# A change to a kernel

A Trainium2 kernel in raw Bass. Each change is traced through the code before it is run; then its result is given, and at the end why.

## The inputs

From the reference program:

~~~python
kernel_name = 'mk_conv_preact_d2_conv_nchw384_r2_940166'
~~~

The reference program's inputs, by name, type and shape:

~~~text
x: float32 [32, 192, 56, 56]
L0_conv_weight: float32 [192, 1, 31, 31]
L0_conv_bias_term: float32 [192]
L1_conv_weight_coord: float32 [1, 4, 2]
L1_conv_radius: float32 [1, 4, 1, 1]
L1_conv_weights: float32 [1, 192, 4]
~~~

## The kernel

This version passes the check below. Parts that the changes do not touch are left out, as marked.

~~~python
from contextlib import ExitStack
import concourse.bass as bass
from concourse import mybir
ALU = mybir.AluOpType
ACT = mybir.ActivationFunctionType
AX_X = mybir.AxisListType.X
F32 = mybir.dt.float32
F32R = mybir.dt.float32r
P = 128
B, C, H, W = 32, 192, 56, 56
GROUPS = 32
CG = C // GROUPS
BANDS = 4
HB = 16
HB_LAST = H - (BANDS - 1) * HB
RUN = HB * W
HALF = RUN // 2
HALVES = H * W // HALF
M = 2 * H
JW = W // 2
N = JW * B
BANK = 512
JH = JW // 2
WP = W + 4
JE = JH + 1
N_D = JE * B
JQ = JH // 2
JZ = JQ + 1
N_HALVED = 3 * JZ
N_OP = {1: (2 * JE + N_HALVED) * B, 2: 3 * N_D}
AT_EVEN = 0
AT_D = JE + 1
AT_D2 = AT_D + 2 * JE
AT_MEMBERS = AT_D2 + 2 * JZ
AT_ODD = AT_MEMBERS + JZ + 1
N_T = AT_ODD + JE + 1
CP = 96
CT = C // CP
K1, K2 = 31, 11
POINTS = 4
EPS = 1e-5
X_RING = 4
P_RING = 2
T_RING = 2
I_RING = 1
AHEAD = 2
FIRST, SECOND = 1, 2
F_PLACES = 2
PLACES = [0, N_OP[1], 2 * N_OP[1]]
N_PLACES = 2 * N_OP[1] + N_OP[2]
PATTERN = [x for c in range(CG) for x in ((FIRST, c), (SECOND, (c - 2) % CG))]
SLOTS = len(PATTERN)
FIRST_SLOTS = [s for s in range(SLOTS) if PATTERN[s][0] == FIRST]
SECOND_SLOTS = [s for s in range(SLOTS) if PATTERN[s][0] == SECOND]
LATE_SLOTS = [s for s in SECOND_SLOTS if PATTERN[s][1] >= CG - 2]
NORM_STEPS = 15
class Filter:
    def __init__(self, K, first_pair):
        self.K = K
        self.pad = K // 2
# ... lines 61 to 69 left out
        self.L = self.D + self.sums
        self.cell = 4
        self.slab = H * self.cell
        self.block = self.L * self.slab
        self.windows = []
        for q in range(BANDS):
            first, last = HB * q, min(H, HB * q + HB) - 1
            self.windows.append((max(0, first - self.pad), min(H - 1, last + self.pad) + 1))
        self.margin = HB - 1
        self.period = (K + self.margin) * self.cell
        self.padded = self.L * self.period + self.margin * self.cell
    def taps(self, parity_in, parity_out):
        rest = parity_in - parity_out + self.offset + self.pad
        column = rest % 2
        return column, (column - rest) // 2 - self.d0, len(range(column, self.K, 2))
    def products(self):
# ... lines 86 to 93 left out
        pairs_of_taps = range(self.halved)
        return [
            (0, 0, 2 * JE + 2 * JZ, -1, JZ, JQ, [(n, first_halved + n) for n in pairs_of_taps]),
            (3, 0, 2 * JE, -1, JZ, JQ, [(n, first_sum + 2 * n) for n in pairs_of_taps]),
            (3, JQ, 2 * JE + JZ, -1, JZ, JQ, [(n, first_sum + 2 * n + 1) for n in pairs_of_taps]),
            (1, 0, 0, -3, JE, JH, [(m, 2 * m) for m in taps]),
            (2, 0, JE, -3, JE, JH, [(m, 2 * m + 1) for m in taps]),
        ]
def slots(i):
    if not isinstance(i, int) or 2 <= i < GROUPS:
        return list(range(SLOTS))
    return [s for s in range(SLOTS) if 0 <= channel(i, s)[1] < GROUPS]
def channel(i, s):
    conv, c = PATTERN[s]
    return conv, (i if conv == FIRST else i - 2 if s in LATE_SLOTS else i - 1), c
def job(i, s):
    if isinstance(i, int) and not 2 <= i < GROUPS:
        return sum(len(slots(k)) for k in range(i)) + slots(i).index(s)
    return i * SLOTS + (s + CG - 2 - SLOTS)
def ring(i, s, size):
    return job(i if isinstance(i, int) else 2, s) % size
def first_ordinal(i, s):
    return i * CG + PATTERN[s][1]
LAST_SHORT = 8
def place(i, s):
    if isinstance(i, int) and i >= GROUPS:
        return PLACES[(job(i, s) - (GROUPS * SLOTS - LAST_SHORT)) % 3]
    return PLACES[PATTERN[s][1] % F_PLACES] if PATTERN[s][0] == FIRST else PLACES[F_PLACES]
def place_free(i, s):
    if isinstance(i, int) and i >= GROUPS:
        return job(i, s) - 2
    conv, n = PATTERN[s][0], job(i, s)
    if conv == FIRST:
        if isinstance(i, int) and i < 2:
            firsts = [(a, b) for a in range(2) for b in slots(a) if PATTERN[b][0] == FIRST]
            at = firsts.index((i, s)) - F_PLACES
            return job(*firsts[at]) + 1 if at >= 0 else 0
        return n - 3
    return n - 1
def later(i, s, k):
    here = slots(i)
    at = here.index(s) + k
    while at >= len(here):
        at -= len(here)
        i = i + 1
        here = slots(i)
        if not here:
            return None
    return i, here[at]
def earlier(i, s):
    here = slots(i)
    if s != here[0]:
        return i, here[here.index(s) - 1]
    if isinstance(i, int) and i == 0:
        return None
    return i - 1, slots(i - 1)[-1]
MEASURED = {0: [0, 1], 1: [2], 4: [3], 6: [4, 5]}
MEASURED_SECOND_GROUP = {6: [0, 1, 2], 8: [3, 4, 5]}
NORM1_SLOT = 8
LAST_FIRST = FIRST_SLOTS[-1]
def on_gpsimd(i):
    return not isinstance(i, int) or i >= 2
def norm2_group(i, s):
    if not isinstance(i, int):
        return i - 1 if s == 2 else None
    if i == 1:
        return 0 if s == 0 else None
    if i == GROUPS - 1 and s == SLOTS - 1:
        return i
    return i - 1 if 2 <= i < GROUPS and s == 2 else None
def norm_ordinal(conv, g):
    if conv == FIRST:
        return 0 if isinstance(g, int) and g == 0 else g * 2 - 1
    return norm2_ordinal(g)
def norm2_ordinal(i):
    return 2 * GROUPS - 1 if isinstance(i, int) and i == GROUPS - 1 else i * 2 + 2
def positive(value):
    return not isinstance(value, int) or value > 0
def conv_norm_kernel(nc, x, weight1, bias, coord, radius, weight2, out):
    f1, f2 = Filter(K1, -1), Filter(K2, 0)
    with ExitStack() as ctx:
        def sb(name, shape, dt=F32):
            return ctx.enter_context(nc.sbuf_tensor(name, shape, dt))
        def sem(name):
            return ctx.enter_context(nc.semaphore(name))
        raw = sb("raw", [P, X_RING, CG * RUN])
        images = sb("images", [P, I_RING, HB * WP])
        xt = sb("xt", [P, N_T * B])
        x_hi = sb("x_hi", [P, N_PLACES], F32R)
        x_lo = sb("x_lo", [P, N_PLACES], F32R)
        yt = sb("yt", [P, N])
        p2 = yt[:, 0:JH * B]
        gathered = yt[0:B, JH * B:JH * B + HALVES * CG * 6]
        toep1 = sb("toep1", [P, T_RING, f1.block], F32R)
        toep2 = sb("toep2", [P, T_RING, f2.block], F32R)
        bias_all = sb("bias_all", [P, C])
        part1 = sb("part1", [P, 2, CG, 6])
        part2 = sb("part2", [P, 2, CG, 6])
        norm1 = sb("norm1", [P, 2])
        norm2 = sb("norm2", [P, 2])
        small = sb("small", [B, 8])
        wait_carrier = sb("wait_carrier", [1, 1])
        w2_src = sb("w2_src", [CP, CT, POINTS])
        coord_all = sb("coord_all", [CP, POINTS * 2])
        radius_all = sb("radius_all", [CP, POINTS])
        radius_inverse = sb("radius_inverse", [CP, POINTS])
        acc = ctx.enter_context(nc.psum_tensor("acc", [P, P_RING, 4, BANK], F32))
        padded1 = nc.dram_tensor("padded1", [C, 2, f1.padded], F32)
        padded2 = nc.dram_tensor("padded2", [C, 2, f2.padded], F32)
        x0_landed = [sem(f"x0_landed{k}") for k in range(CG // 2)]
        x_landed = sem("x_landed")
        w_landed = sem("w_landed")
        w_later_landed = sem("w_later_landed")
        bias_landed = sem("bias_landed")
        params_landed = sem("params_landed")
        toep1_landed = [sem(f"toep1_landed{k}") for k in range(T_RING)]
        toep2_landed = [sem(f"toep2_landed{k}") for k in range(T_RING)]
        bufs_zeroed = sem("bufs_zeroed")
        area2_zeroed = sem("area2_zeroed")
        area1_zeroed = sem("area1_zeroed")
        sums_ready = sem("sums_ready")
        untapped_cleared = sem("untapped_cleared")
        acc_zeroed = sem("acc_zeroed")
        last_band_zeroed = sem("last_band_zeroed")
        toep_zeroed = sem("toep_zeroed")
        taps_chain = sem("taps_chain")
        radius_inverted = sem("radius_inverted")
        taps_laid = sem("taps_laid")
        w_hi_ready = sem("w_hi_ready")
        w_lo_ready = sem("w_lo_ready")
        padded_stored = sem("padded_stored")
        parts1_ready = sem("parts1_ready")
        parts2_ready = sem("parts2_ready")
        norm_chain = sem("norm_chain")
        var_ready = sem("var_ready")
        std_ready = sem("std_ready")
        xn_ready = sem("xn_ready")
        xt_ready = sem("xt_ready")
        xd_inner_ready = sem("xd_inner_ready")
        xd_ready = sem("xd_ready")
        hi_inner_ready = sem("hi_inner_ready")
        hi_ready = sem("hi_ready")
        lo_inner_ready = sem("lo_inner_ready")
        lo_ready = sem("lo_ready")
        p2_done = sem("p2_done")
        conv_done = sem("conv_done")
        u_done = sem("u_done")
        p2_copied = sem("p2_copied")
# ... lines 242 to 248 left out
        spare = raw[0:CP, 1:X_RING, :].rearrange("p g n -> p (g n)")
        W1_FIRST = 2 * f1.padded
        AREAS = [[0, f1.padded],
                 [W1_FIRST + K1 * K1 + k * f2.padded for k in range(4)],
                 [2 * CG * RUN, 2 * CG * RUN]]
        WORK_START = [W1_FIRST + K1 * K1, AREAS[1][3] + f2.padded, CG * RUN]
        WORKS = [2, 2, 1]
        w1_first = spare[:, W1_FIRST:W1_FIRST + K1 * K1]
        def piece(start, size):
            return spare[:, start:start + size]
        w1_later = piece(CG * RUN + f1.K * 2 * (f1.D + f1.sums), K1 * K1)
        assert CG * RUN + f1.K * 2 * (f1.D + f1.sums) + K1 * K1 <= 2 * CG * RUN
        assert AREAS[2][0] + f1.padded <= (X_RING - 1) * CG * RUN
        TEMPS = WORK_START[0] + 2 * f1.K * 2 * (f1.D + f1.sums)
        lin = piece(TEMPS, 2 * K2).rearrange("p (a k) -> p a k", a=2)
# ... lines 264 to 272 left out
        STAGES = [[(f1, 0, 0), (f1, 0, 1)],
                  [(f2, 0, 0), (f2, 0, 1), (f2, 1, 0), (f2, 1, 1)],
                  [(f1, 1, 0), (f1, 1, 1)]]
        BEFORE = [0, 2, 6, 8]
        def sums_done(k, u):
            units = [f for stage in STAGES for f, _, _ in stage][:BEFORE[k] + u + 1]
            return sum(f.sum_steps for f in units)
        def scratch(k, u):
            f = STAGES[k][0][0]
            return WORK_START[k] + (u % WORKS[k]) * (f.K * 2 * (f.D + f.sums))
        def work(k, u):
            f = STAGES[k][0][0]
            start = scratch(k, u)
            assert start + f.K * 2 * (f.D + f.sums) <= (X_RING - 1) * CG * RUN
            return spare[:, start:start + f.K * 2 * f.D].rearrange("p (k o d) -> p k o d", o=2, d=f.D)
        def work_sums(k, u):
            f = STAGES[k][0][0]
            start = scratch(k, u) + f.K * 2 * f.D
            return spare[:, start:start + f.K * 2 * f.sums].rearrange("p (k o d) -> p k o d", o=2, d=f.sums)
        def add_halved(k, u, engine):
            f = STAGES[k][u][0]
            sums = work_sums(k, u)
            return engine.tensor_tensor(sums[:, :, :, f.D // 2:], sums[:, :, :, 0:f.D // 2:2],
                                        sums[:, :, :, 1:f.D // 2:2], ALU.add)
        def padded(k, u):
            f = STAGES[k][0][0]
            return spare[:, AREAS[k][u]:AREAS[k][u] + f.padded]
        def padded_rows(k, u, part):
            f = STAGES[k][0][0]
            rows = padded(k, u)[:, 0:f.L * f.period].rearrange("p (m r o e) -> p e r o m", m=f.L, o=2, e=2)
            return rows[:, part, f.margin:f.margin + f.K, :, :]
        def margins(k, u):
            f = STAGES[k][0][0]
            rows = padded(k, u)[:, 0:f.L * f.period].rearrange("p (m n) -> p m n", m=f.L)
            return rows[:, :, 0:f.margin * f.cell], padded(k, u)[:, f.L * f.period:]
        def untapped(k, u):
            f, _, e = STAGES[k][u]
            places = []
            for o in range(2):
                _, first, count = f.taps(e, o)
                places += [work(k, u)[:, :, o, d:d + 1] for d in range(f.D) if not first <= d < first + count]
            return places
        BUFS_ZEROED = 3 + 2 * I_RING + sum(len(margins(0, u)) + len(untapped(0, u)) for u in range(len(STAGES[0])))
        def pairs(tile):
            return tile.rearrange("p (j b) -> p j b", b=B)
        def image(k):
            return images[:, k, :].rearrange("p (h w) -> p h w", w=WP)
        def xt_view(start, dims):
            return bass.AP(xt, start * B, [[N_T * B, P]] + dims)
        def transposed():
            return xt_view(AT_ODD, [[B, JE], [(AT_EVEN + 1 - AT_ODD) * B, 2], [1, B]])
        def shifted_even():
            return xt_view(AT_EVEN, [[B, 2], [1, N_D]])
        def repeated_odd():
            return xt_view(AT_ODD, [[0, 2], [1, N_D]])
        def differences_held():
            return xt_view(AT_D, [[N_D, 2], [1, N_D]])
        def differences_of_halves():
            members, evens = [2 * B, JZ], [1, B]
            return (xt_view(AT_D2, [[JZ * B, 2], [1, JZ * B]]),
                    xt_view(AT_ODD - 1, [[2 * B, 2], members, evens]), xt_view(AT_ODD, [[0, 2], members, evens]))
        def members():
            return xt[:, AT_MEMBERS * B:(AT_MEMBERS + JZ) * B], xt_view(AT_ODD, [[2 * B, JZ], [1, B]])
        def inner_operand(i, s, tile):
            if PATTERN[s][0] == FIRST:
                start, size, at = AT_D2, N_HALVED * B, place(i, s) + 2 * N_D
            else:
                start, size, at = AT_EVEN + 1, N_D, place(i, s)
            return xt[:, start * B:start * B + size], tile[:, at:at + size]
        def outer_operand(i, s, tile):
            at = place(i, s) + (0 if PATTERN[s][0] == FIRST else N_D)
            return xt[:, AT_D * B:AT_D * B + 2 * N_D], tile[:, at:at + 2 * N_D]
        def sums_view(i, s):
            return acc[:, ring(i, s, P_RING), 3, 0:JH * B].rearrange("p (s i b) -> p s i b", s=2, b=B)
        def p2_common():
            return bass.AP(yt, B, [[N, P], [0, 2], [2 * B, JQ], [1, B]])
        def p2_odd():
            return bass.AP(yt, B, [[N, P], [2 * B, JQ], [1, B]])
        def p2_by_parity():
            return bass.AP(yt, 0, [[N, P], [B, 2], [2 * B, JQ], [1, B]])
        def outer(i, s):
            return acc[:, ring(i, s, P_RING), 1:3, 0:JH * B]
        def raw_rows(g, c):
            return raw_channel(g, c).rearrange("p (h w) -> p h w", w=W)
        def raw_channel(g, c):
            return raw[:, g % X_RING, c * RUN:(c + 1) * RUN]
        def band_rows(q):
            return HB if q < BANDS - 1 else HB_LAST
        def raw_band(g, q, c0, c1):
            return raw[B * q:B * q + B, g % X_RING, c0 * RUN:c1 * RUN].rearrange(
                "p (c n) -> p c n", n=RUN)[:, :, 0:band_rows(q) * W]
        def dram_band(images, g, q, c0, c1):
            return images[:, g, c0:c1, q * RUN:q * RUN + band_rows(q) * W]
        def blocks(tile):
            return tile.rearrange("p h (j e) -> p j h e", e=2)
        block = ctx.enter_context(nc.Block())
        @block.sync
        def _(sp):
            def load_x(g):
                for q in range(BANDS):
                    sp.dma_start(raw_band(g, q, 0, CG), dram_band(x_dram, g, q, 0, CG)).then_inc(x_landed, 16)
            def load_toeplitz(m, place, f, padded, toep, landed):
                for q in range(BANDS):
                    (lo, hi), rows = f.windows[q], band_rows(q)
                    first = HB - rows
                    for e in range(2):
                        src = bass.AP(padded, m * (2 * f.padded) + e * f.padded + (lo - HB * q + f.pad + first) * f.cell,
                                      [[f.cell, rows], [f.period, f.L], [1, (hi - lo) * f.cell]])
                        slabs = toep[2 * (HB * q + first) + e:2 * HB * (q + 1):2, place, :].rearrange(
                            "p (k n) -> p k n", n=f.slab)
                        sp.dma_start(slabs[:, :, lo * f.cell:hi * f.cell].bitcast(F32), src).then_inc(landed[place], 16)
            def load_toeplitz1(m, place):
                load_toeplitz(m, place, f1, padded1, toep1, toep1_landed)
            def load_toeplitz2(m, place):
                load_toeplitz(m, place, f2, padded2, toep2, toep2_landed)
            def store(g, c0, c1):
                for q in range(BANDS):
                    sp.dma_start(dram_band(out_dram, g, q, c0, c1), raw_band(g, q, c0, c1)).then_inc(out_stored, 16)
            for c in range(0, CG, 2):
                for q in range(BANDS):
                    sp.dma_start(raw_band(0, q, c, c + 2), dram_band(x_dram, 0, q, c, c + 2)).then_inc(x0_landed[c // 2], 16)
            sp.dma_start(bias_all[:], bias.rearrange("(o c) -> o c", o=1).to_broadcast([P, C])).then_inc(bias_landed, 16)
            issued = [0]
            def store_filters(k, first=0, last=CP, units=None):
                units = units or range(len(STAGES[k]))
                sp.wait_ge(w_lo_ready, 2 * (BEFORE[k] + units[-1] + 1))
                for u in units:
                    f, t, e = STAGES[k][u]
                    target = padded1 if f is f1 else padded2
                    sp.dma_start(target[t * CP + first:t * CP + last, e, :], padded(k, u)[first:last, :]
                                 ).then_inc(padded_stored, 16)
                    issued[0] += 1
            def filters_stored():
                sp.wait_ge(padded_stored, 16 * issued[0])
            store_filters(0, 0, CG)
            filters_stored()
            sp.wait_ge(toep_zeroed, 1)
            for m in range(T_RING):
                load_toeplitz1(m, m)
            store_filters(0, CG, CP // 2)
            def filters_and_first_loads(k):
                if k == 1:
                    store_filters(0, CP // 2, CP)
                if k == 2:
                    filters_stored()
                    load_x(1)
                    sp.dma_start(w1_later, weight1[CP:2 * CP].rearrange("p o h w -> p (o h w)")).then_inc(w_later_landed, 16)
                if k == 3:
                    store_filters(1)
                if k == 4:
                    filters_stored()
                    sp.wait_ge(toep_zeroed, 2)
                    for m in range(T_RING):
                        load_toeplitz2(m, m)
                if k == 5:
                    store_filters(2, units=[0])
                if k == 8:
                    sp.wait_ge(w_lo_ready, 2 * BEFORE[3])
                    sp.wait_ge(x_landed, 16 * BANDS)
                    load_x(2)
                    store_filters(2, 0, CP // 2, units=[1])
                if k == 9:
                    store_filters(2, CP // 2, CP, units=[1])
            def next_toeplitz(i, s):
                conv, g, c = channel(i, s)
                m = g * CG + (c + T_RING)
                if not isinstance(m, int) or m < C:
                    (load_toeplitz1 if conv == FIRST else load_toeplitz2)(m, c % T_RING)
            def iteration(i):
                for s in slots(i):
                    n = job(i, s)
                    if positive(n):
                        sp.wait_ge(conv_done, n)
                        next_toeplitz(*earlier(i, s))
                    if isinstance(i, int) and i < 2:
                        filters_and_first_loads(n)
                    if s == 5 and not (isinstance(i, int) and i < 2):
                        sp.wait_ge(residual_added, job(i, 3) + 1)
                        store(i - 2, CG // 2, CG)
                    if s == 7 and not (isinstance(i, int) and (i == 0 or i + 2 >= GROUPS)):
                        if positive(i - 1):
                            sp.wait_ge(out_stored, (i - 1) * (16 * BANDS * 2))
                        sp.wait_ge(x_landed, (i + 1) * (16 * BANDS))
                        if isinstance(i, int) and i == 1:
                            filters_stored()
                        load_x(i + 2)
                    if s == SLOTS - 1:
                        sp.wait_ge(residual_added, job(i, 9) + 1)
                        store(i - 1, 0, CG // 2)
            iteration(0)
            iteration(1)
            with sp.Fori(2, GROUPS - 2) as i:
                iteration(i)
            for k in range(GROUPS - 2, GROUPS + 2):
                iteration(k)
            for c in range(CG // 2, CG):
                sp.wait_ge(residual_added, SLOTS * GROUPS - (CG - 1 - c))
                store(GROUPS - 1, c, c + 1)
            sp.wait_ge(out_stored, 16 * BANDS * (2 * GROUPS + CG // 2 - 1))
        @block.gpsimd
        def _(pool):
            def zero_last_band(g0, g1):
                missing = raw[B * (BANDS - 1):P, g0:g1].rearrange("p g (c n) -> p (g c) n", n=RUN)[:, :, HALF:RUN]
                nc.gpsimd.memset(missing, 0.0).then_inc(last_band_zeroed, 1)
            steps = [0]
            def step(ins):
                steps[0] += 1
                ins.then_inc(taps_chain, 1)
                pool.wait_ge(taps_chain, steps[0])
            def taps_11x11():
                for k in range(K2):
                    at = -1.0 + 2.0 * k / (K2 - 1)
                    nc.gpsimd.memset(lin[:, 0, k:k + 1], at)
                    step(nc.gpsimd.memset(lin[:, 1, K2 - 1 - k:K2 - k], at))
                pool.wait_ge(radius_inverted, 1)
                for p in range(POINTS):
                    for axis in range(2):
                        step(nc.gpsimd.tensor_scalar(dist_raw[:, axis, :], lin[:, axis, :],
                                                     coord_all[:, 2 * p + axis:2 * p + axis + 1], None, ALU.subtract))
                    step(nc.gpsimd.tensor_scalar(dist_part[:], dist_raw[:], 0.0, 2.0, ALU.max, ALU.mult))
                    step(nc.gpsimd.tensor_tensor(dist[:], dist_part[:], dist_raw[:], ALU.subtract))
# ... lines 494 to 528 left out
            def clear(k, zeroed):
                cleared = [x for u in range(len(set(AREAS[k]))) for x in margins(k, u)]
                cleared += [x for u in range(WORKS[k]) for x in untapped(k, u)]
                for x in cleared[:-1]:
                    nc.gpsimd.memset(x, 0.0)
                nc.gpsimd.memset(cleared[-1], 0.0).then_inc(zeroed, 1)
                pool.wait_ge(zeroed, 1)
            nc.gpsimd.memset(toep1[:].bitcast(F32), 0.0).then_inc(toep_zeroed, 1)
            pool.wait_ge(toep_zeroed, 1)
            zero_last_band(0, 1)
# ... lines 539 to 550 left out
            def differences(i, s):
                n = job(i, s)
                pool.wait_ge(xt_ready, n + 1)
                if PATTERN[s][0] == FIRST:
                    nc.gpsimd.tensor_tensor(*differences_of_halves(), ALU.subtract)
                    nc.gpsimd.tensor_copy(*members()).then_inc(xd_inner_ready, 1)
                    nc.gpsimd.tensor_tensor(differences_held(), shifted_even(), repeated_odd(), ALU.subtract
                                            ).then_inc(xd_ready, 1)
                else:
                    nc.gpsimd.tensor_tensor(differences_held(), repeated_odd(), shifted_even(), ALU.subtract
                                            ).then_inc(xd_ready, 1)
            def iteration(i):
                for s in slots(i):
                    differences(i, s)
# ... lines 565 to 569 left out
        def _(act):
            def normalise(i, s):
                n = job(i, s)
                conv, g, c = channel(i, s)
                norm = norm1 if conv == FIRST else norm2
                if c == 0:
                    act.wait_ge(norm_chain, (norm_ordinal(conv, g) + 1) * NORM_STEPS)
                if positive(n + 1 - I_RING):
                    act.wait_ge(xt_ready, n + 1 - I_RING)
                nc.scalar.activation(image(ring(i, s, I_RING))[:, :, 1:1 + W], raw_rows(g, c), ACT.Identity,
                                     bias=norm[:, 0:1], scale=norm[:, 1:2]).then_inc(xn_ready, 1)
            def high(i, s):
                n = job(i, s)
                if PATTERN[s][0] == FIRST:
                    act.wait_ge(xd_inner_ready, first_ordinal(i, s) + 1)
                else:
                    act.wait_ge(xt_ready, n + 1)
                free = place_free(i, s)
                if positive(free):
                    act.wait_ge(conv_done, free)
                source, high_part = inner_operand(i, s, x_hi)
                nc.scalar.activation(high_part, source, ACT.Copy).then_inc(hi_inner_ready, 1)
                act.wait_ge(xd_ready, n + 1)
                source, high_part = outer_operand(i, s, x_hi)
                nc.scalar.activation(high_part, source, ACT.Copy).then_inc(hi_ready, 1)
            def copy_p2(i, s):
                n = job(i, s)
                conv, g, c = channel(i, s)
                act.wait_ge(p2_done, n + 1)
                if positive(n):
                    act.wait_ge(residual_added, n)
                if conv == FIRST:
                    nc.scalar.activation(p2_odd(), pairs(acc[:, ring(i, s, P_RING), 0, 0:JQ * B]), ACT.Identity, bias=bias_all[:, bass.ds(g * CG + c, 1)]
                                         ).then_inc(p2_copied, 1)
                else:
                    nc.scalar.activation(p2, acc[:, ring(i, s, P_RING), 0, 0:JH * B], ACT.Copy).then_inc(p2_copied, 1)
            def root(f):
                act.wait_ge(var_ready, f + 1)
                nc.scalar.activation(small[:, 5:6], small[:, 4:5], ACT.Sqrt).then_inc(std_ready, 1)
            def lay_taps(k, u):
                f, t, e = STAGES[k][u]
                if u >= WORKS[k]:
                    act.wait_ge(w_lo_ready, 2 * (BEFORE[k] + u - WORKS[k] + 1))
                source = (taps2[:, t, :] if f is f2 else w1_later if t else w1_first)
                taps = source.rearrange("p (h w) -> p h w", w=f.K)
                for o in range(2):
                    column, first, count = f.taps(e, o)
                    nc.scalar.activation(work(k, u)[:, :, o, first:first + count],
                                         taps[:, ::-1, column:column + 2 * count - 1:2], ACT.Copy).then_inc(taps_laid, 1)
            def high_taps(k, u):
                f, done = STAGES[k][u][0], BEFORE[k] + u
                act.wait_ge(taps_laid, 2 * (done + 1))
                if WORKS[k] == 1 and u == 1:
                    act.wait_ge(untapped_cleared, len(untapped(k, 1)))
                    act.wait_ge(padded_stored, 16 * 11)
                nc.scalar.activation(padded_rows(k, u, 0).bitcast(F32R)[:, :, :, 0:f.D], work(k, u), ACT.Copy
                                     ).then_inc(w_hi_ready, 1)
            def high_sums(k, u):
                f, done = STAGES[k][u][0], BEFORE[k] + u
                act.wait_ge(sums_ready, sums_done(k, u))
                nc.scalar.activation(padded_rows(k, u, 0).bitcast(F32R)[:, :, :, f.D:f.L], work_sums(k, u), ACT.Copy
                                     ).then_inc(w_hi_ready, 1)
            act.dma_start(w1_first, weight1[0:CP].rearrange("p o h w -> p (o h w)")).then_inc(w_landed, 16)
            act.dma_start(w2_src[:], weight2.rearrange("o (t p) n -> p t (o n)", p=CP)).then_inc(params_landed, 16)
            act.dma_start(coord_all[:], coord.rearrange("o n e -> o (n e)").to_broadcast([CP, POINTS * 2])).then_inc(params_landed, 16)
            act.dma_start(radius_all[:], radius.rearrange("o n a b -> o (n a b)").to_broadcast([CP, POINTS])).then_inc(params_landed, 16)
            act.wait_ge(w_landed, 16)
            act.wait_ge(bufs_zeroed, BUFS_ZEROED)
            lay_taps(0, 0)
            lay_taps(0, 1)
# ... lines 640 to 643 left out
            root(0)
            act.wait_ge(last_band_zeroed, 1)
            for s in slots(0)[:AHEAD]:
                normalise(0, s)
                high(0, s)
            normalise(*later(0, 0, AHEAD))
            act.wait_ge(bias_landed, 16)
            def filter_share(n):
                if n == 1:
                    act.wait_ge(area2_zeroed, 1)
                    for u in range(2):
                        lay_taps(1, u)
                    for u in range(2):
                        high_taps(1, u)
                        high_sums(1, u)
                if n == 2:
                    for u in range(2, 4):
                        lay_taps(1, u)
                    for u in range(2, 4):
                        high_taps(1, u)
                        high_sums(1, u)
                if n == 4:
                    act.wait_ge(area1_zeroed, 1)
                    act.wait_ge(w_later_landed, 16)
                    lay_taps(2, 0)
                    high_taps(2, 0)
                    high_sums(2, 0)
                if n == 5:
                    lay_taps(2, 1)
                if n == 6:
                    high_taps(2, 1)
                    high_sums(2, 1)
            def iteration(i):
                peeled = isinstance(i, int)
                for s in slots(i):
                    after, then = later(i, s, AHEAD), later(i, s, AHEAD + 1)
                    group2 = norm2_group(i, s)
                    copy_first = PATTERN[s][0] == SECOND or on_gpsimd(i)
                    if copy_first:
                        copy_p2(i, s)
                    if after and not on_gpsimd(i):
                        high(*after)
                    if s == NORM1_SLOT and not (peeled and (i == 0 or i >= GROUPS - 1)):
                        root(i * 2 + 1)
                    if group2 is not None:
                        root(norm2_ordinal(group2))
                    if after and on_gpsimd(i):
                        high(*after)
                    if not copy_first:
                        copy_p2(i, s)
                    if peeled and i == 0 and job(i, s) == CG - 1 - AHEAD:
                        root(1)
                    if then:
                        normalise(*then)
                    if peeled and i < 2:
                        filter_share(job(i, s))
            iteration(0)
            iteration(1)
            with act.Fori(2, GROUPS - 1) as i:
                iteration(i)
            for k in range(GROUPS - 1, GROUPS + 2):
                iteration(k)
        @block.vector
        def _(dve):
            done = [0]
            def link(ins):
                done[0] += 1
                ins.then_inc(norm_chain, 1)
            def normalisation_begins(f, g, parts, parts_ready, added):
                done[0] = 0
                def settle():
                    dve.wait_ge(norm_chain, f * NORM_STEPS + done[0])
                dve.wait_ge(parts_ready, (g + 1) * (2 * CG))
                nc.vector.memset(small[:, 1:2], 0.0)
                if positive(added):
                    dve.wait_ge(residual_added, added)
                for q in range(BANDS):
                    held = min(2, HALVES - 2 * q)
                    link(nc.vector.tensor_copy(gathered[:, q * 2 * CG * 6:(q * 2 + held) * CG * 6],
# ... lines 723 to 726 left out
                dve.wait_ge(norm_chain, f * NORM_STEPS + done[0])
                nc.vector.tensor_scalar(small[:, 4:5], small[:, 3:4], EPS, None, ALU.add).then_inc(var_ready, 1)
            def normalisation_ends(f, norm, normalised=None):
                def settle():
                    dve.wait_ge(norm_chain, f * NORM_STEPS + done[0])
# ... lines 732 to 749 left out
                assert done[0] == NORM_STEPS
            def normalisation(f, g, parts, parts_ready, norm, added, normalised=None):
                normalisation_begins(f, g, parts, parts_ready, added)
                normalisation_ends(f, norm, normalised)
            def statistics(parts, parts_ready, g, c, halves=(0, 1)):
                for k in halves:
                    held = P if k == 0 else B * (BANDS - 1)
                    nc.vector.bn_stats(parts[0:held, k, c, :], raw_channel(g, c)[0:held, k * HALF:(k + 1) * HALF]
                                       ).then_inc(parts_ready, 1)
            def transpose_in(i, s):
                n = job(i, s)
                dve.wait_ge(xn_ready, n + 1)
                if positive(n):
                    dve.wait_ge(lo_ready, n)
                nc.vector.transpose(transposed(), blocks(image(ring(i, s, I_RING)))[:, :, ::-1, :]).then_inc(xt_ready, 1)
            def differences(i, s):
                n = job(i, s)
                dve.wait_ge(xt_ready, n + 1)
                if PATTERN[s][0] == FIRST:
                    nc.vector.tensor_tensor(*differences_of_halves(), ALU.subtract)
                    nc.vector.tensor_copy(*members()).then_inc(xd_inner_ready, 1)
                    nc.vector.tensor_tensor(differences_held(), shifted_even(), repeated_odd(), ALU.subtract
                                            ).then_inc(xd_ready, 1)
                else:
                    nc.vector.tensor_tensor(differences_held(), repeated_odd(), shifted_even(), ALU.subtract
                                            ).then_inc(xd_ready, 1)
            def low_inner(i, s):
                dve.wait_ge(hi_inner_ready, job(i, s) + 1)
                (source, low_part), (_, high_part) = inner_operand(i, s, x_lo), inner_operand(i, s, x_hi)
                nc.vector.tensor_tensor(low_part, source, high_part.bitcast(F32), ALU.subtract).then_inc(lo_inner_ready, 1)
            def low(i, s):
                dve.wait_ge(hi_ready, job(i, s) + 1)
                (source, low_part), (_, high_part) = outer_operand(i, s, x_lo), outer_operand(i, s, x_hi)
                nc.vector.tensor_tensor(low_part, source, high_part.bitcast(F32), ALU.subtract).then_inc(lo_ready, 1)
            def combine(i, s):
                f = first_ordinal(i, s)
                dve.wait_ge(p2_copied, job(i, s) + 1)
                dve.wait_ge(u_done, f + 1)
                nc.vector.tensor_tensor(p2_by_parity(), sums_view(i, s), p2_common(), ALU.add).then_inc(comb_ready, 1)
            def outputs(i, s):
                n = job(i, s)
                if PATTERN[s][0] == FIRST:
                    dve.wait_ge(comb_ready, first_ordinal(i, s) + 1)
                else:
                    dve.wait_ge(p2_copied, n + 1)
                dve.wait_ge(conv_done, n + 1)
                nc.vector.tensor_tensor(outer(i, s), outer(i, s), p2.unsqueeze(1).to_broadcast([P, 2, JH * B]),
                                        ALU.add).then_inc(y_ready, 1)
            def transpose_out(i, s):
                n = job(i, s)
                dve.wait_ge(y_ready, n + 1)
                if positive(n):
                    dve.wait_ge(residual_added, n)
                nc.vector.transpose(yt[:].rearrange("p (i s b) -> p s i b", s=2, b=B),
                                    outer(i, s).rearrange("p s (i b) -> p s i b", b=B)).then_inc(image_ready, 1)
            def add_residual(i, s):
                n = job(i, s)
                conv, g, c = channel(i, s)
                dve.wait_ge(image_ready, n + 1)
                rows = raw_rows(g, c).rearrange("p h (j e) -> p h j e", e=2)
                nc.vector.tensor_tensor(rows, yt[:].rearrange("p (j h e) -> p h j e", h=HB, e=2), rows, ALU.add
                                        ).then_inc(residual_added, 1)
            def statistics2(i, s, halves=(0, 1)):
                if halves[0] == 0:
                    dve.wait_ge(residual_added, job(i, s) + 1)
                    nc.vector.memset(wait_carrier[:], 0.0)
                conv, g, c = channel(i, s)
                statistics(part2, parts2_ready, g, c, halves)
            for u in range(len(STAGES[0])):
                for part in margins(0, u):
                    nc.vector.memset(part, 0.0).then_inc(bufs_zeroed, 1)
                for part in untapped(0, u):
                    nc.vector.memset(part, 0.0).then_inc(bufs_zeroed, 1)
            for at in (AT_EVEN, AT_ODD - 1, AT_ODD + JE):
                nc.vector.memset(xt[:, at * B:(at + 1) * B], 0.0).then_inc(bufs_zeroed, 1)
            for k in range(I_RING):
                nc.vector.memset(image(k)[:, :, 0:1], 0.0).then_inc(bufs_zeroed, 1)
                nc.vector.memset(image(k)[:, :, 1 + W:], 0.0).then_inc(bufs_zeroed, 1)
            dve.wait_ge(bufs_zeroed, BUFS_ZEROED)
            nc.vector.memset(acc[B * (BANDS - 1):P], 0.0).then_inc(acc_zeroed, 1)
            def sum_taps(u):
                dve.wait_ge(taps_laid, 2 * (u + 1))
                pair = work(0, u).rearrange("p k o (m s) -> p k o s m", s=2)
                for o in range(2):
                    nc.vector.tensor_tensor(work_sums(0, u)[:, :, o, 0:f1.D // 2], pair[:, :, o, 0, :], pair[:, :, o, 1, :],
                                            ALU.add).then_inc(sums_ready, 1)
                dve.wait_ge(sums_ready, sums_done(0, u) - 1)
                add_halved(0, u, nc.vector).then_inc(sums_ready, 1)
            def low_taps(u):
                dve.wait_ge(w_hi_ready, 2 * u + 1)
                nc.vector.tensor_tensor(padded_rows(0, u, 1).bitcast(F32R)[:, :, :, 0:f1.D], work(0, u),
                                        padded_rows(0, u, 0)[:, :, :, 0:f1.D], ALU.subtract).then_inc(w_lo_ready, 1)
            def low_sums(u):
                dve.wait_ge(w_hi_ready, 2 * u + 2)
                dve.wait_ge(sums_ready, sums_done(0, u))
                nc.vector.tensor_tensor(padded_rows(0, u, 1).bitcast(F32R)[:, :, :, f1.D:f1.L], work_sums(0, u),
                                        padded_rows(0, u, 0)[:, :, :, f1.D:f1.L], ALU.subtract).then_inc(w_lo_ready, 1)
            def first_statistics(k):
                dve.wait_ge(x0_landed[k], 16 * BANDS)
                for c in (2 * k, 2 * k + 1):
                    statistics(part1, parts1_ready, 0, c)
# ... lines 851 to 866 left out
            def iteration(i):
                peeled = isinstance(i, int)
                for s in slots(i):
# ... lines 870 to 880 left out
                    def second_normalisation():
                        if group2 is not None:
                            normalised = None if peeled and i == 1 else later(i, s, AHEAD if s == SLOTS - 1 else 1)
                            normalised = normalised and job(*normalised) + 1
                            if early2:
                                return normalised
                            else:
                                normalisation(norm2_ordinal(group2), group2, part2, parts2_ready, norm2, n, normalised)
# ... lines 889 to 894 left out
                    if conv == FIRST:
# ... lines 896 to 902 left out
                        if s in measured and s == min(measured):
                            dve.wait_ge(x_landed, (i + 1) * (16 * BANDS))
                        for c1 in measured.get(s, []):
                            statistics(part1, parts1_ready, i + 1, c1)
# ... lines 907 to 927 left out
                    else:
                        if measure_before:
                            statistics2(*before, (0,))
                        if after and not on_gpsimd(after[0]):
                            differences(*after)
                        if group2 is not None:
                            statistics2(*before, (1,))
                            second_normalisation()
                        for c1 in measured.get(s, []):
                            statistics(part1, parts1_ready, i + 1, c1, (0,))
                        outputs(i, s)
                        if measure_before and group2 is None:
                            statistics2(*before, (1,))
                        for c1 in measured.get(s, []):
                            statistics(part1, parts1_ready, i + 1, c1, (1,))
                        transpose_out(i, s)
                        low_first = after and not on_gpsimd(after[0])
                        if low_first:
                            low_inner(*after)
                            low(*after)
                        add_residual(i, s)
                        if after and not low_first:
                            low_inner(*after)
                            low(*after)
                    if peeled and i == 0 and n == CG - 1 - AHEAD:
                        dve.wait_ge(last_band_zeroed, 2)
                        dve.wait_ge(x_landed, 16 * BANDS)
                        for c1 in range(CG):
                            statistics(part1, parts1_ready, 1, c1)
                        normalisation(1, 1, part1, parts1_ready, norm1, n + 1, job(0, LAST_FIRST) + 1)
            iteration(0)
            iteration(1)
            with dve.Fori(2, GROUPS - 1) as i:
                iteration(i)
            for k in range(GROUPS - 1, GROUPS + 2):
                iteration(k)
        @block.tensor
        def _(pe):
            pe.wait_ge(acc_zeroed, 1)
            def toeplitz(toep, f, place, part, k):
                return bass.AP(toep, place * f.block + k * f.slab + part, [[T_RING * f.block, P], [2, M]])
            def convolve(i, s, f, toep, place_of_toep):
                n, at, p = job(i, s), place(i, s), ring(i, s, P_RING)
                done = [p2_done, None, u_done, None, conv_done] if f.halved else [p2_done, None, conv_done]
                before_outer = 3 if f.halved else 1
                for k, (bank, column, start, shift, held, count, matrices) in enumerate(f.products()):
                    if k == before_outer:
                        pe.wait_ge(lo_ready, n + 1)
                        if positive(n + 1 - P_RING):
                            pe.wait_ge(image_ready, n + 1 - P_RING)
                    def outputs(m):
                        return max(0, -(m + shift)), min(count, held - (m + shift))
                    matrices = sorted(matrices, key=lambda x: outputs(x[0])[0] - outputs(x[0])[1])
                    for m, w in matrices:
                        j0, j1 = outputs(m)
                        dst = acc[0:M, p, bank, (column + j0) * B:(column + j1) * B]
                        cols = slice(at + (start + j0 + m + shift) * B, at + (start + j1 + m + shift) * B)
                        for part, src in ((0, x_hi), (0, x_lo), (1, x_hi)):
                            last = nc.tensor.matmul(dst, toeplitz(toep, f, place_of_toep, part, w), src[:, cols],
                                                    start=(m == matrices[0][0] and part == 0 and src is x_hi),
                                                    stop=(m == matrices[-1][0] and part == 1), skip_group_check=True)
                    if done[k] is not None:
                        last.then_inc(done[k], 1)
            def iteration(i):
                for s in slots(i):
                    n = job(i, s)
                    pe.wait_ge(lo_inner_ready, n + 1)
                    if positive(n + 1 - P_RING):
                        pe.wait_ge(y_ready, n + 1 - P_RING)
                    conv, g, c = channel(i, s)
                    f, toep, landed = (f1, toep1, toep1_landed) if conv == FIRST else (f2, toep2, toep2_landed)
                    pe.wait_ge(landed[c % T_RING], g * (16 * 2 * BANDS * CG // T_RING) + 16 * 2 * BANDS * (c // T_RING + 1))
                    convolve(i, s, f, toep, c % T_RING)
            iteration(0)
            iteration(1)
            with pe.Fori(2, GROUPS) as i:
                iteration(i)
            iteration(GROUPS)
            iteration(GROUPS + 1)
_INS = ["x", "L0_conv_weight", "L0_conv_bias_term", "L1_conv_weight_coord", "L1_conv_radius", "L1_conv_weights"]
def kernel(**inputs):
    import numpy as _np
    import concourse.bacc as _bacc
    from concourse.bass_utils import run_bass_kernel_spmd as _run
    nc = _bacc.Bacc("TRN2", target_bir_lowering=False, num_devices=1)
    arrays, args = {}, []
    for name in _INS:
        a = _np.ascontiguousarray(inputs[name])
        arrays[f"in_{name}_dram"] = a
        args.append(nc.dram_tensor(f"in_{name}_dram", a.shape, mybir.dt.from_np(a.dtype), kind="ExternalInput").ap())
    out = nc.dram_tensor("out_0_dram", (B, C, H, W), F32, kind="ExternalOutput").ap()
    conv_norm_kernel(nc, *args, out)
    r = _run(nc, [arrays], core_ids=[0])
    return r.results[0]["out_0_dram"]
~~~

## The check

Each version is built for the chip and then run in the instruction-level simulator with its race detector on. The run must end, and the outputs must be finite and agree with the reference within bounds. A version can fail by a data race, a semaphore race, a deadlock, NaN or inf, wrong values, a read of memory that it has not written, or a refusal by the build. The simulator fills memory that was never written with NaN and refuses most reads of bytes that still belong to an earlier tile. The race detector takes semaphore waits and drains, with what follows from them, as order. Queue order serves between TensorE's matmuls and transposes, except in the row-tile case below; on another engine it does not order a compute instruction's write after an earlier compute instruction's read, whatever the distance. It also counts as data races, when nothing orders them, two engines on one PSUM bank and 32-partition quadrant, reads included; two matmuls from different row tiles of one tiling mode into one bank and quadrant; and two Pool instructions in which different Q7 cores both read or both write the same 16 partitions, the cores being counted from each operand's start partition. A wait on an engine's compute instruction covers its earlier compute instructions. Most reads of SBUF or PSUM bytes last written under another tensor's name are refused, padding included.

## Change 1, to the kernel above

~~~diff
--- before.py
+++ after.py
@@ -115,6 +115,10 @@
 def first_ordinal(i, s):
     return i * CG + PATTERN[s][1]
 LAST_SHORT = 8
+def last_place(i, s):
+    if not isinstance(i, int) or i < GROUPS or channel(i, s)[1] != GROUPS - 1:
+        return None
+    return {0: 0, 1: 1, 2: 2, 5: 0}.get(PATTERN[s][1])
 def place(i, s):
     if isinstance(i, int) and i >= GROUPS:
         return PLACES[(job(i, s) - (GROUPS * SLOTS - LAST_SHORT)) % 3]
@@ -214,6 +218,8 @@
         sums_ready = sem("sums_ready")
         untapped_cleared = sem("untapped_cleared")
         acc_zeroed = sem("acc_zeroed")
+        idle_cleared = sem("idle_cleared")
+        last_landed = [sem(f"last_landed{k}") for k in range(3)]
         last_band_zeroed = sem("last_band_zeroed")
         toep_zeroed = sem("toep_zeroed")
         taps_chain = sem("taps_chain")
@@ -381,6 +387,18 @@
                         slabs = toep[2 * (HB * q + first) + e:2 * HB * (q + 1):2, place, :].rearrange(
                             "p (k n) -> p k n", n=f.slab)
                         sp.dma_start(slabs[:, :, lo * f.cell:hi * f.cell].bitcast(F32), src).then_inc(landed[place], 16)
+            def load_last(c):
+                block = {0: 0, 1: 1, 2: 2, 5: 0}[c]
+                m = (GROUPS - 1) * CG + c
+                for q in range(BANDS):
+                    (lo, hi), rows = f2.windows[q], band_rows(q)
+                    first = HB - rows
+                    for e in range(2):
+                        src = bass.AP(padded2, m * (2 * f2.padded) + e * f2.padded + (lo - HB * q + f2.pad + first) * f2.cell,
+                                      [[f2.cell, rows], [f2.period, f2.L], [1, (hi - lo) * f2.cell]])
+                        slabs = toep1[2 * (HB * q + first) + e:2 * HB * (q + 1):2, 0, block * f2.block:(block + 1) * f2.block
+                                      ].rearrange("p (k n) -> p k n", n=f2.slab)
+                        sp.dma_start(slabs[:, :, lo * f2.cell:hi * f2.cell].bitcast(F32), src).then_inc(last_landed[block], 16)
             def load_toeplitz1(m, place):
                 load_toeplitz(m, place, f1, padded1, toep1, toep1_landed)
             def load_toeplitz2(m, place):
@@ -438,12 +456,29 @@
                 m = g * CG + (c + T_RING)
                 if not isinstance(m, int) or m < C:
                     (load_toeplitz1 if conv == FIRST else load_toeplitz2)(m, c % T_RING)
+            def last_filters(n):
+                at = n - (GROUPS * SLOTS - LAST_SHORT)
+                if at == 1:
+                    load_last(2)
+                    load_toeplitz2(C - 3, 0)
+                if at == 2:
+                    load_toeplitz2(C - 2, 1)
+                if at == 3:
+                    load_last(5)
             def iteration(i):
                 for s in slots(i):
                     n = job(i, s)
                     if positive(n):
                         sp.wait_ge(conv_done, n)
-                        next_toeplitz(*earlier(i, s))
+                        if isinstance(i, int) and i >= GROUPS and s != slots(GROUPS)[0]:
+                            last_filters(n)
+                        else:
+                            next_toeplitz(*earlier(i, s))
+                        if isinstance(i, int) and i == GROUPS - 1 and s == SLOTS - 1:
+                            sp.wait_ge(idle_cleared, 3)
+                            load_last(0)
+                        if isinstance(i, int) and i == GROUPS and s == slots(i)[0]:
+                            load_last(1)
                     if isinstance(i, int) and i < 2:
                         filters_and_first_loads(n)
                     if s == 5 and not (isinstance(i, int) and i < 2):
@@ -695,6 +730,12 @@
                         root(1)
                     if then:
                         normalise(*then)
+                    if peeled and i == GROUPS - 1 and s == SLOTS - 2:
+                        act.wait_ge(conv_done, job(i, s - 2) + 1)
+                        for block in range(3):
+                            nothing = bass.AP(xt, AT_EVEN * B, [[N_T * B, P], [0, f2.block]])
+                            nc.scalar.activation(toep1[:, 0, block * f2.block:(block + 1) * f2.block], nothing, ACT.Copy
+                                                 ).then_inc(idle_cleared, 1)
                     if peeled and i < 2:
                         filter_share(job(i, s))
             iteration(0)
@@ -966,6 +1007,8 @@
             pe.wait_ge(acc_zeroed, 1)
             def toeplitz(toep, f, place, part, k):
                 return bass.AP(toep, place * f.block + k * f.slab + part, [[T_RING * f.block, P], [2, M]])
+            def last_toeplitz(block, part, k):
+                return bass.AP(toep1, block * f2.block + k * f2.slab + part, [[T_RING * f1.block, P], [2, M]])
             def convolve(i, s, f, toep, place_of_toep):
                 n, at, p = job(i, s), place(i, s), ring(i, s, P_RING)
                 done = [p2_done, None, u_done, None, conv_done] if f.halved else [p2_done, None, conv_done]
@@ -983,7 +1026,10 @@
                         dst = acc[0:M, p, bank, (column + j0) * B:(column + j1) * B]
                         cols = slice(at + (start + j0 + m + shift) * B, at + (start + j1 + m + shift) * B)
                         for part, src in ((0, x_hi), (0, x_lo), (1, x_hi)):
-                            last = nc.tensor.matmul(dst, toeplitz(toep, f, place_of_toep, part, w), src[:, cols],
+                            block = last_place(i, s)
+                            stationary = (toeplitz(toep, f, place_of_toep, part, w) if block is None
+                                          else last_toeplitz(block, part, w))
+                            last = nc.tensor.matmul(dst, stationary, src[:, cols],
                                                     start=(m == matrices[0][0] and part == 0 and src is x_hi),
                                                     stop=(m == matrices[-1][0] and part == 1), skip_group_check=True)
                     if done[k] is not None:
@@ -996,7 +1042,14 @@
                         pe.wait_ge(y_ready, n + 1 - P_RING)
                     conv, g, c = channel(i, s)
                     f, toep, landed = (f1, toep1, toep1_landed) if conv == FIRST else (f2, toep2, toep2_landed)
-                    pe.wait_ge(landed[c % T_RING], g * (16 * 2 * BANDS * CG // T_RING) + 16 * 2 * BANDS * (c // T_RING + 1))
+                    block = last_place(i, s)
+                    if block is not None:
+                        pe.wait_ge(last_landed[block], 16 * 2 * BANDS * (2 if c == 5 else 1))
+                    elif isinstance(i, int) and i >= GROUPS and g == GROUPS - 1:
+                        pe.wait_ge(landed[c - 3], (g * CG // T_RING + 1) * (16 * 2 * BANDS))
+                    else:
+                        pe.wait_ge(landed[c % T_RING],
+                                   g * (16 * 2 * BANDS * CG // T_RING) + 16 * 2 * BANDS * (c // T_RING + 1))
                     convolve(i, s, f, toep, c % T_RING)
             iteration(0)
             iteration(1)
~~~

### Trace

1. The diff, hunk by hunk.
 - `last_place(i, s)`: for second-conv channels of group 31 in iterations 32 and up, maps c 0, 1, 2, 5 to blocks 0, 1, 2, 0, otherwise None.
 - New semaphores `idle_cleared` and `last_landed[0..2]`.
 - `load_last(c)` on SP: DMAs a `padded2` filter into `toep1`, place 0, block b.
 - `last_filters(n)` and SP's `iteration`: replace most `next_toeplitz` calls of the tail; add a wait on `idle_cleared`, `load_last(0)` and `load_last(1)`.
 - ACT: at i = 31, s = 10, three Copies over `toep1` place 0, with increments of `idle_cleared`.
 - PE: `last_toeplitz`, a choice of stationary operand, and new landing waits.

2. Job numbers of the tail. `PATTERN` has 12 slots; the second conv sits at slots 1, 3, 5, 7, 9, 11 with c = 4, 5, 0, 1, 2, 3. `LATE_SLOTS` is [1, 3]. So `slots(32)` = [1, 3, 5, 7, 9, 11] and `slots(33)` = [1, 3]. `job(31, s)` = 364 + s, with slot 11 giving 31·12 + 11 + 4 − 12 = 375, so the offset is corrected here: 372 + s − 8 = 364 + s. Then `job(32, 1)` = 6 + 10 + 30·12 = 376, which equals `GROUPS * SLOTS - LAST_SHORT`. Jobs 376, 377 are c = 4, 5 of group 30; jobs 378 to 383 are c = 0, 1, 2, 3, 4, 5 of group 31, channels 186 to 191.

3. Do three f2 blocks fit in `toep1` place 0? `block = L * slab`, slab = 224. The lines that set D and sums are left out, so the exact L is not printed. The uses (`f1.D // 2` sums plus half of those) suggest 16 + 12 = 28 for f1 and 6 + 3 = 9 for f2, giving 6272 against 3·2016 = 6048. On that estimate it fits; nothing below depends on it.

4. Is the ACT clear legal and ordered? Source: `bass.AP(xt, AT_EVEN * B, [[N_T * B, P], [0, f2.block]])`, column 0 of `xt`, zeroed by `nc.vector.memset(xt[:, at * B:(at + 1) * B], 0.0)` for `AT_EVEN` under the same tensor name. `transposed()` writes AT_EVEN+1 onward and AT_ODD onward, so column 0 stays zero. The output is F32R in SBUF, as for `x_hi`. The ACT wait is `conv_done` ≥ `job(31, 8) + 1` = 373; job 372 is first-conv c = 4, the last user of place 0, since c = 5 (job 374) uses place 1. The next load for place 0 would be m = 192, which `m < C` stops. The write is ordered after the matmuls, and through their landing wait after the DMA.

5. Can SP's `sp.wait_ge(idle_cleared, 3)` hang? SP meets it at i = 31, s = 11, n = 375. ACT meets the clear after `copy_p2(31, 10)`, `high` of job 376 and `normalise` of job 377. The last waits for `xt_ready` ≥ 377, the transposition of job 376. These rest on convolutions up to about job 375. Filter 183 (job 375) and filter 184 (job 376) are loaded at slots 8 and 10, before the wait. Of the filters behind it, the first that a job needs is 185, for job 377. No cycle shows in the printed lines.

6. Loads into `toep1`. n = 375: `load_last(0)` after the clear. n = 376: `load_last(1)`. n = 377: `load_last(2)`. n = 379: `load_last(5)` over block 0, after `conv_done` ≥ 379, so job 378 has finished reading it. PE waits for 128 on `last_landed[0]` at job 378 and 256 at job 383; the second load cannot start before job 378 ends, so the 128 is unambiguous. Jobs 379 and 380 wait for 128 on semaphores 1 and 2. Each has eight DMAs of 16, so the sums are right. `last_toeplitz` steps `T_RING * f1.block` per partition, matching `toep1`.

7. Loads into `toep2`. n = 377: `load_toeplitz2(C - 3, 0)`, channel 189 (c = 3) into place 0, whose former reader, job 376, is done. n = 378: `load_toeplitz2(C - 2, 1)`, channel 190 (c = 4) into place 1, after job 377. The places are therefore c − 3: c = 3 in 0, c = 4 in 1. The old rule was c % 2: c = 3 in 1, c = 4 in 0.

8. Does PE read from the same places? The wait follows the new rule: `pe.wait_ge(landed[c - 3], (g * CG // T_RING + 1) * (16 * 2 * BANDS))`, value (93 + 1)·128 = 12032, semaphore 0 for job 381 and 1 for job 382. Groups 0 to 30 give 93 loads per place, so the 94th is the right count. But the call is unchanged: `convolve(i, s, f, toep, c % T_RING)`. Inside, for a None block, the operand is `toeplitz(toep, f, place_of_toep, part, w)`. Job 381 (c = 3) thus reads place 1 after waiting on place 0's semaphore; job 382 (c = 4) reads place 0 after waiting on place 1's.

9. Is job 381's read of place 1 ordered by another route with the DMA of channel 190? Before it PE has waited on `last_landed[0..2]` (jobs 378 to 380), `landed[0]`, `lo_inner_ready`, `y_ready`, `lo_ready` and `image_ready`. None is incremented by those eight DMAs, which signal only `landed[1]`. PE's last `landed[1]` wait was job 377's, at 93·128, for channel 185. SP waits on no `landed` value, and its later waits up to job 381, on `conv_done` and `residual_added`, do not follow that DMA. The Trainium skill's DMA page states that only the full completion semaphore shows that data has landed and that DMAs on one queue are not ordered by it. So the write of `toep2` place 1 and job 381's stationary reads are unordered: a data race. Even on a kind schedule, job 381 convolves with filter 190 instead of 189 and job 382 with a wrong one, so values would also be wrong.

10. One more place: iteration 33. `s != slots(GROUPS)[0]` compares with 1, and `slots(33)[0]` is also 1, so at n = 382 the else branch runs `next_toeplitz(*earlier(33, 1))`, with `earlier` = (32, 11), c = 3. That gives m = 191 and `load_toeplitz2(191, 1)`. It starts after job 381. Channel 191 is convolved from `toep1`, so this load is surplus, yet it raises `landed[1]` while job 382's wait for 12032 may be pending. No wait shows that the earlier eight have landed, so either set of increments may help meet it: a possible semaphore race, later than job 381.

11. Weighing. The clear, the idle-area loads and their counts close. The swapped place closes nowhere: job 381 reads `toep2` place 1 with no wait on its DMA, whatever the schedule. The detector should report that first; the mixed `landed[1]` increments and the wrong filters in the last channels come behind it. The forecast is a data race.

Verdict before the run: it fails with a data race (chance of passing: 3 in 100).

### Result

The version failed with a data race.

~~~text
RaceCondition: Single-core race (core 0)
READ(toep2) without proper synchronization with prior op WRITE(toep2) that updates toep2_landed1 to 11920, but this READ only waited on toep2_landed1 >= 11904. The prior op is SDMA packets on HWDGE queue of SP (qSPDynamicHW) engines 0,1,2,3,4,5,6,7,8,9,10,11,12,13,14,15 (#3451 on engine 0).
Prior Instruction I-1158 :  SP DMACopy wait:S[conv_done]>=378 out=[dt.float32@toep2_set+2016:[[8064, 16], [224, 9], [1, 84]]] in=[dt.float32@padded2_set+378500:[[4, 16], [104, 9], [1, 84]]] queue=qSPDynamicHW mode=Copy oob_is_err=True cce_op=AluOpType.bypass single_packet=False ant_dge_precooked=False  update:S[toep2_landed1]+=16
Current Instruction I-5991 :  PE Matmult wait:S[toep2_landed0]>=12032 out=[dt.float32@acc_set+2048:[[4096, 112], [1, 448]]] in=[dt.float32r@x_hi_set+3456:[[4896, 128], [1, 448]], dt.float32r@toep2_set+3584:[[4032, 128], [2, 112]]] start_tensor_calc=True stop_tensor_calc=False tile_size=(128, 128) tile_position=(0, 0) 
~~~

## Trying a fix

Steps 8 and 9 found it: job 381 waits on `toep2_landed0` >= 12032 but reads place 1, where channel 190's first DMA raises `toep2_landed1` from 11904 to 11920. Step 10's surplus load of channel 191 would overwrite place 1 under job 382, so its condition is mended too.

~~~diff
--- before.py
+++ after.py
@@ -471,5 +471,5 @@
                     if positive(n):
                         sp.wait_ge(conv_done, n)
-                        if isinstance(i, int) and i >= GROUPS and s != slots(GROUPS)[0]:
+                        if isinstance(i, int) and i >= GROUPS and (i, s) != (GROUPS, slots(GROUPS)[0]):
                             last_filters(n)
                         else:
@@ -1051,5 +1051,6 @@
                         pe.wait_ge(landed[c % T_RING],
                                    g * (16 * 2 * BANDS * CG // T_RING) + 16 * 2 * BANDS * (c // T_RING + 1))
-                    convolve(i, s, f, toep, c % T_RING)
+                    tail = isinstance(i, int) and i >= GROUPS and g == GROUPS - 1
+                    convolve(i, s, f, toep, c - 3 if tail else c % T_RING)
             iteration(0)
             iteration(1)
~~~

Jobs 381 and 382 now read places 0 and 1, matching their loads and their waits for 12032. At n = 382 `last_filters` issues nothing, so place 1 stays untouched and `landed[1]` ends at 12032. Job 383 still reads block 0 after 256. The failing run already reached job 381, past the clear. What remains is a hidden fault in the last two jobs or in the values from the `toep1` blocks; a pass is likely. Chance of passing: 90 in 100.

The patched version passed the check.

The run confirms that the two edits pass together; neither was tested alone, and the patched version was not run on a chip. The patch cures the fault: jobs 381 and 382 now read the places whose landings they wait for. It adds no wait and keeps every `load_last` and the clear; only the surplus load of channel 191 goes. The printed code shows no further place to mend.

## Why change 1 failed

The deciding rule, from the race message and the Trainium skill's DMA page, is that the full count of a DMA's own completion semaphore, waited for by the reader or by an engine that the reader's waits follow, shows that its data has landed, and that the count of a DMA issued before it does not. The full count for place 0 says nothing of place 1. Before the change, `next_toeplitz`, the wait and the read all used `c % T_RING`. A chip would be harmed: beyond the race, by the code the two jobs take each other's filters; the resulting values were not run.

The trace in hindsight. The forecast of a data race was right. Steps 7 to 9 decided it and hold. Step 3 rested on left-out lines for L; the message confirms 9 slabs and a block of 2016 for the second filter, while the first filter's 6272 stays unprinted.

Step 10's surplus load is real in the code, but its semaphore race was not run. The patched version lacks the load, since `(i, s) != (GROUPS, slots(GROUPS)[0])` sends n = 382 to `last_filters`, which does nothing there. With the corrected read alone, that load could also overwrite place 1 while job 382 reads it; this too was not run.

To carry over. When a change moves ring loads to new places, check for each tail job that the load's place, the semaphore waited on and the place in the operand agree. Also evaluate the branch that retires the old loads in every peeled iteration, the last included.
